# A change to a kernel

A Trainium2 kernel in Tile for eight cores. Each change is traced through the code before it is run; then its result is given, and at the end why.

## The inputs

From the reference program:

~~~python
kernel_name = 'mk_conv_attn_hybrid_d2_conv_nhwc128_r2_4745e6'
~~~

The reference program's inputs, by name, type and shape, before any split over the cores:

~~~text
x: bfloat16 [8, 32, 32, 64]
L0_conv_kernel: bfloat16 [3, 3, 64, 64]
L0_conv_bias: bfloat16 [64]
L0_conv_offset_w: bfloat16 [3, 3, 64, 18]
L0_conv_offset_b: bfloat16 [18]
L1_attn_Wq: bfloat16 [64, 64]
L1_attn_bq: bfloat16 [64]
L1_attn_Wk: bfloat16 [64, 64]
L1_attn_bk: bfloat16 [64]
L1_attn_Wv: bfloat16 [64, 64]
L1_attn_bv: bfloat16 [64]
L1_ffn_gate_w: bfloat16 [32, 64]
L1_ffn_gate_b: bfloat16 [32]
L1_ffn_weight1: bfloat16 [32, 65, 256]
L1_ffn_weight2: bfloat16 [32, 257, 64]
~~~

## The kernel

This version passes the check below.

~~~python
import contextlib
import numpy as np
import ml_dtypes
from concourse import bass, mybir
from concourse.libnrt import PhysicalAddress
from concourse.replica_groups import get_dma_mask_from_physical, logical_to_physical_core_id
ACT = mybir.ActivationFunctionType
ALU = mybir.AluOpType
AX = mybir.AxisListType
BF = mybir.dt.bfloat16
F32 = mybir.dt.float32
I32 = mybir.dt.int32
NA, NX = 6, 19
NPIX = NA * NX
NR = NA + NX
G1 = 18 + 4 * NR
G0 = 5 * NR
GW = 248
NT = 8
def input_shard_spec():
    return {"x": (("core_a", "core_b", "hbm"), None, None, None)}
def _tap_row(k):
    return 18 + NR * (k - 5) if k >= 5 else NR * k
def _consts():
    bf = ml_dtypes.bfloat16
    p = np.arange(128)
    maskq = np.where(p[None, :] > p[:, None], -1e12, 0.0)
    same = (p[None, :] % 32 == p[:, None] % 32).astype(np.float32)
    masks = np.concatenate([maskq, maskq.T, same], axis=1).astype(np.float32).astype(bf)
    sel = np.zeros((128, 9, 128), np.float32)
    coord = np.zeros((128, GW + 1024), np.float32)
    for o in range(18):
        coord[32 + o, o] = 1.0
    for k in range(9):
        r0 = _tap_row(k)
        kx = k % 3
        col0 = r0 if k >= 5 else G1 + r0
        for a in range(NA):
            sel[r0 + a, k, a * NX:(a + 1) * NX] = 1.0
            coord[0, col0 + a] = 2 - a
            coord[1, col0 + a] = 1.0
            coord[32 + 2 * k, col0 + a] = 1.0
        for xi in range(NX):
            sel[r0 + NA + xi, k, xi:NPIX:NX] = 1.0
            coord[0, col0 + NA + xi] = kx - 1 - xi
            coord[2, col0 + NA + xi] = 1.0
            coord[32 + 2 * k + 1, col0 + NA + xi] = 1.0
    pos = np.arange(1024)
    h, w = pos // 32, pos % 32
    coord[0, GW:] = 1.0
    coord[1, GW:] = h % 2
    coord[2, GW:] = np.where(w < 16, w, w - 13)
    coord[32:50, GW:] = 1.0
    return masks, sel.reshape(128, -1).astype(bf), coord.astype(bf)
REACH = 2.0
def _general_consts():
    p = np.arange(128)
    pos = np.arange(1024)
    hw = np.stack([pos // 32, pos % 32]).astype(np.float32)
    pick = np.zeros((64, 18, 128), np.float32)
    for r in range(18):
        pick[r, r] = 1.0
        pick[32 + r % 2, r] = 1.0
    base = np.zeros((128, 9, 9), np.float32)
    for k in range(9):
        for t in range(8):
            base[:, k, t] = k // 3 - 1 - (4 * t + p // 32)
        base[:, k, 8] = k % 3 - 1 - p % 32
    return hw, pick.reshape(64, -1), base.reshape(128, -1)
def _general_deform(tc, nc, t1, x_tok, gp, rep, crd, ones, cbias, kernel):
    PE, DVE, SC, GP, SY = nc.tensor, nc.vector, nc.scalar, nc.gpsimd, nc.sync
    d_hw, d_pick, d_base = (nc.inline_tensor(c, name=n) for c, n in zip(_general_consts(), ("c_hw", "c_pick", "c_base")))
    kf = kernel.rearrange("y x c f -> (y x) c f")
    with tc.tile_pool(name="gsb", bufs=1) as gb, tc.tile_pool(name="gwk", bufs=2) as gw, tc.psum_pool(name="gps", bufs=1) as gs:
        offs = gb.tile([64, 1024], F32, name="g_offs")
        DVE.memset(offs[:], 0.0)
        SY.dma_start(out=offs[32:34, :], in_=d_hw[:, :])
        zero = gb.tile([128, 512], BF, name="g_zero")
        DVE.memset(zero[:], 0.0)
        gn = gb.tile([64, 32, 32], BF, name="g_gn")
        DVE.tensor_copy(gn[:], gp[0:64, 3:35, 1:33])
        gnf = gn[:].rearrange("c h w -> c (h w)")
        for hf in range(2):
            D = gs.tile([128, 512], F32, name="g_D", tag="d0", bufs=2)
            r0 = 3 + 16 * hf
            PE.matmul(D[:], lhsT=crd[:, 0:128], rhs=crd[:, GW + 512 * hf:GW + 512 * hf + 512], start=True, stop=False)
            for ch in range(6):
                ky, xo = ch % 3, (0 if ch < 3 else 2)
                PE.matmul(D[:], lhsT=rep[:, ch, 0:128], rhs=gp[:, r0 + ky - 1:r0 + ky + 15, xo:xo + 32], start=False, stop=(ch == 5))
            DVE.tensor_copy(offs[0:18, hf * 512:(hf + 1) * 512], D[0:18, :])
        acc = gs.tile([128, NT, 64], F32, name="g_acc", tag="a", bufs=1)
        PE.matmul(acc[:], lhsT=ones[:, 0:128], rhs=cbias[:].unsqueeze(1).to_broadcast([128, NT, 64]), start=True, stop=True)
        DVE.tensor_add(t1[:], acc[:], x_tok[:, :, 0, :])
        with tc.For_i(0, 9, 1) as k:
            pick = gb.tile([64, 2, 128], F32, name="g_pick")
            SY.dma_start(out=pick[:].rearrange("r a n -> r (a n)"), in_=d_pick[:, bass.ds(k * 256, 256)])
            base = gb.tile([128, 9], F32, name="g_base")
            SY.dma_start(out=base[:], in_=d_base[:, bass.ds(k * 9, 9)])
            wk = gb.tile([64, 64], BF, name="g_wk")
            SY.dma_start(out=wk[:].unsqueeze(1), in_=kf[bass.ds(k, 1)].rearrange("k c f -> c k f"))
            def hat(D, bias, name):
                h = gw.tile([128, 512], F32, name=name)
                SC.activation(h[:], D[:], ACT.Abs, bias=bias)
                DVE.tensor_scalar(h[:], h[:], 1.0, 1.0, op0=ALU.min, op1=ALU.subtract)
                return h
            yp = gs.tile([128, NT, 64], F32, name="g_yp", tag="y", bufs=1)
            for t in range(NT):
                PE.matmul(yp[:, t, :], lhsT=gnf[:, t * 128:(t + 1) * 128], rhs=wk[:], start=True, stop=True)
            Y = gb.tile([128, NT, 64], BF, name="g_Y")
            DVE.tensor_copy(Y[:], yp[:])
            ac = gs.tile([128, NT, 64], F32, name="g_ac", tag="a", bufs=1)
            PE.matmul(ac[:], lhsT=zero[:, 0:128], rhs=zero[:], start=True, stop=False)
            for hf in range(2):
                Dd = []
                for a in range(2):
                    D = gs.tile([128, 512], F32, name=f"g_D{a}", tag=f"d{a}", bufs=2)
                    PE.matmul(D[:], lhsT=pick[:, a, :], rhs=offs[:, hf * 512:(hf + 1) * 512], start=True, stop=True)
                    Dd.append(D)
                hx = hat(Dd[1], base[:, 8:9], "g_hx")
                for t in range(NT):
                    hy = hat(Dd[0], base[:, t:t + 1], "g_hy")
                    Sg = gw.tile([128, 512], BF, name="g_S")
                    DVE.tensor_mul(Sg[:], hy[:], hx[:])
                    for j in range(4):
                        PE.matmul(ac[:, 4 * hf + j, :], lhsT=Sg[:, j * 128:(j + 1) * 128], rhs=Y[:, t, :], start=False,
                                  stop=(hf == 1 and t == NT - 1 and j == 3))
            DVE.tensor_add(t1[:], t1[:], ac[:])
def kernel(tc, ins, outs):
    nc = tc.nc
    PE, DVE, SC, GP, SY = nc.tensor, nc.vector, nc.scalar, nc.gpsimd, nc.sync
    masks, sel, coord = _consts()
    d_mask = nc.inline_tensor(masks, name="c_mask")
    d_sel = nc.inline_tensor(sel, name="c_sel")
    d_coord = nc.inline_tensor(coord, name="c_coord")
    out = outs[0][:]
    ins = {k: v[:] for k, v in ins.items()}
    with tc.tile_pool(name="sb", bufs=1) as sb, tc.tile_pool(name="wk", bufs=3) as wk:
        SC.preload_act_table_set("natural_log_exp_and_others")
        x_tok = sb.tile([128, NT, 2, 64], BF, name="x_tok")
        xs = ins["x"].rearrange("b h w c -> (b h w) c").rearrange("(j p) c -> p j c", p=128)
        SY.dma_start(out=x_tok[:, 0:4, 0, :], in_=xs[:, 0:4])
        SC.dma_start(out=x_tok[:, 4:8, 0, :], in_=xs[:, 4:8])
        ow = sb.tile([128, 6, 18], BF, name="ow")
        off_w = ins["L0_conv_offset_w"]
        SY.dma_start(out=ow[0:64, 0:3, :], in_=off_w[:, 0].rearrange("y c o -> c y o"))
        SY.dma_start(out=ow[64:128, 0:3, :], in_=off_w[:, 1].rearrange("y c o -> c y o"))
        SY.dma_start(out=ow[0:64, 3:6, :], in_=off_w[:, 2].rearrange("y c o -> c y o"))
        ident = sb.tile([128, 128], BF, name="ident")
        GP.memset(ident[:], 1.0)
        GP.affine_select(ident[:], ident[:], pattern=[[-1, 128]], compare_op=ALU.is_equal, fill=0.0, base=0, channel_multiplier=1)
        ident = ident[:]
        obr = sb.tile([64, 1], BF, name="obr")
        GP.dma_start(out=obr[32:50, :], in_=ins["L0_conv_offset_b"].unsqueeze(1))
        crd = sb.tile([128, GW + 1024], BF, name="crd")
        GP.dma_start(out=crd[:], in_=d_coord[:, :])
        prt = sb.tile([64, 2, 32, 2], F32, name="prt")
        GP.memset(prt[:], 1.0 / 2048)
        GP.affine_select(prt[:], prt[:], pattern=[[0, 2], [-2, 32], [0, 2]], compare_op=ALU.is_ge, fill=0.0, base=0, channel_multiplier=1)
        GP.affine_select(prt[:], prt[:], pattern=[[0, 2], [2, 32], [0, 2]], compare_op=ALU.is_ge, fill=0.0, base=1, channel_multiplier=-1)
        selt = sb.tile([128, 9, 128], BF, name="selt")
        SY.dma_start(out=selt[:], in_=d_sel[:, :].rearrange("p (k n) -> p k n", k=9))
        ones = sb.tile([128, 512], BF, name="ones")
        DVE.memset(ones[:], 1.0)
        nones = sb.tile([128, 128], BF, name="nones")
        DVE.memset(nones[:], -1.0)
        eps = sb.tile([128, 1], F32, name="eps")
        DVE.memset(eps[:], 1e-5)
        rep = sb.tile([128, 6, GW], BF, name="rep")
        DVE.memset(rep[64:128, 3:6, :], 0.0)
        DVE.memset(rep[:, :, G1 + G0:], 0.0)
        gp = sb.tile([128, 38, 34], BF, name="gp")
        DVE.memset(gp[:], 0.0)
        w2 = sb.tile([128, 2, 3, 64], BF, name="w2")
        DVE.memset(w2[:], 0.0)
        cbias = sb.tile([128, 64], BF, name="cbias")
        DVE.memset(cbias[:], 0.0)
        wqkv = sb.tile([128, 3, 64], BF, name="wqkv")
        DVE.memset(wqkv[64:128], 0.0)
        gwT = sb.tile([128, 32], BF, name="gwT")
        DVE.memset(gwT[64:128], 0.0)
        ker = ins["L0_conv_kernel"]
        w01 = sb.tile([128, 3, 64], BF, name="w01")
        for hf in range(2):
            SY.dma_start(out=w01[64 * hf:64 * hf + 64], in_=ker[hf].rearrange("x c f -> c x f"))
            SY.dma_start(out=w2[64 * hf:64 * hf + 64, hf], in_=ker[2].rearrange("x c f -> c x f"))
        SY.dma_start(out=cbias[0:1, :], in_=ins["L0_conv_bias"].unsqueeze(0))
        cb = sb.tile([128, 384], BF, name="cb")
        SY.dma_start(out=cb[:], in_=d_mask[:, :])
        maskq, maskk, same = cb[:, 0:128], cb[:, 128:256], cb[:, 256:384]
        for n, (a, b) in enumerate((("L1_attn_Wq", "L1_attn_bq"), ("L1_attn_Wk", "L1_attn_bk"), ("L1_attn_Wv", "L1_attn_bv"))):
            SY.dma_start(out=wqkv[0:64, n, :], in_=ins[a])
            SY.dma_start(out=wqkv[64:65, n, :], in_=ins[b].unsqueeze(0))
        gw = sb.tile([32, 64], BF, name="gw")
        for t in range(2):
            SY.dma_start(out=gw[16 * t:16 * t + 16], in_=ins["L1_ffn_gate_w"][t::2])
        gbr = sb.tile([128, 32], BF, name="gbr")
        SY.dma_start(out=gbr[64:65, :], in_=ins["L1_ffn_gate_b"].unsqueeze(0))
        w1t = sb.tile([128, 16, 256], BF, name="w1t")
        for t in range(2):
            SY.dma_start(out=w1t[64 * t:64 * t + 64], in_=ins["L1_ffn_weight1"][t::2, 0:64].rearrange("e d h -> d e h"))
        b1 = sb.tile([32, 256], BF, name="b1")
        for t in range(2):
            SY.dma_start(out=b1[16 * t:16 * t + 16], in_=ins["L1_ffn_weight1"][t::2, 64, :])
        w2t = sb.tile([128, 2, 32, 64], BF, name="w2t")
        for ch in range(2):
            SY.dma_start(out=w2t[:, ch], in_=ins["L1_ffn_weight2"][:, ch * 128:(ch + 1) * 128, :].rearrange("e p o -> p e o"))
        b2 = sb.tile([32, 64], BF, name="b2")
        for t in range(2):
            SY.dma_start(out=b2[16 * t:16 * t + 16], in_=ins["L1_ffn_weight2"][t::2, 256, :])
        def replicate(eng, dst, src):
            P = src.shape[0]
            eng.tensor_copy(dst[:, :, 0:18], src)
            for c0, k0, nk in ((18, 5, 4), (G1, 0, 5)):
                v = dst[:, :, c0:c0 + nk * NR].rearrange("p n (k r) -> p n k r", k=nk)
                s = src[:, :, 2 * k0:2 * (k0 + nk)].rearrange("p n (k t) -> p n k t", t=2)
                eng.tensor_copy(v[:, :, :, 0:NA], s[:, :, :, 0:1].to_broadcast([P, 3, nk, NA]))
                eng.tensor_copy(v[:, :, :, NA:NR], s[:, :, :, 1:2].to_broadcast([P, 3, nk, NX]))
        replicate(GP, rep[:, 0:3], ow[:, 0:3])
        replicate(DVE, rep[0:64, 3:6], ow[0:64, 3:6])
        obf = sb.tile([64, 1], F32, name="obf")
        GP.tensor_copy(obf[32:50], obr[32:50])
        crm = GP.tensor_scalar(crd[32:50, 0:GW], crd[32:50, 0:GW], obf[32:50], None, op0=ALU.mult)
        ev = [sb.tile([128, 7, 256], BF, name=f"ev{h}") for h in range(2)]
        nT = sb.tile([128, 1024], BF, name="nT")
        n2T = sb.tile([128, 1024], BF, name="n2T")
        with tc.issue_after(crm.ins):
            for z in (nT, n2T):
                GP.memset(z[64:128, :], 0.0)
                GP.memset(z[64:65, :], 1.0)
        S = sb.tile([NPIX, 9, 1024], BF, name="S")
        win = sb.tile([128, 66, 64], BF, name="win")
        lnh = [sb.tile([128, 1024], BF, name=f"lnh{g}") for g in range(2)]
        gh = sb.tile([128, 39 * NX], BF, name="gh")
        GP.memset(gh[:, 38 * NX:], 0.0)
        t1 = sb.tile([128, NT, 64], F32, name="t1")
        far = sb.tile([18, 1024], BF, name="far")
        farb = sb.tile([128, 1], BF, name="farb")
        fari = sb.tile([1, 1], I32, name="fari")
        vaug = sb.tile([128, NT, 65], BF, name="vaug")
        t2 = sb.tile([128, NT, 64], BF, name="t2")
        t2T = sb.tile([64, 1024], BF, name="t2T")
        n1 = sb.tile([128, NT, 64], BF, name="n1")
        n2 = sb.tile([128, NT, 64], BF, name="n2")
        uT = sb.tile([128, 1024], BF, name="uT")
        Msb = sb.tile([128, 128], BF, name="Msb")
        wT = sb.tile([64, 2, 65], BF, name="wT")
        cand = sb.tile([32, 4, 8], F32, name="cand")
        samef = sb.tile([128, 128], F32, name="samef")
        onesf = sb.tile([128, 64], F32, name="onesf")
        pld = sb.tile([128, 32], BF, name="pld")
        eye2 = sb.tile([128, 64], BF, name="eye2")
        ot4 = sb.tile([128, 4, 32], BF, name="ot4")
        own = sb.tile([128, 2, 16], F32, name="own")
        Abig = sb.tile([128, 4, 256], BF, name="Abig")
        with tc.issue_after(crm.ins):
            GP.memset(vaug[:, :, 64:65], 1.0)
            GP.memset(Msb[:], 0.0)
            GP.tensor_copy(gwT[64:65, :].rearrange("p (t m) -> p t m", t=2), gbr[64:65, :].rearrange("p (m t) -> p t m", t=2))
            GP.tensor_copy(samef[:], same)
            GP.memset(onesf[:], 1.0)
            GP.memset(pld[:], 0.0)
            GP.tensor_copy(eye2[0:64], ident[0:64, 0:64])
            GP.tensor_copy(eye2[64:128], ident[64:128, 64:128])
            GP.memset(own[:], 0.0)
            for t in range(2):
                GP.memset(own[64 * t:64 * t + 64, t], 1.0)
            GP.memset(Abig[:], 0.0)
            for e in ev:
                GP.memset(e[:], 0.0)
        def rstd(dst, var):
            SC.activation(dst, var, ACT.Ln, bias=eps[:])
            SC.activation(dst, dst, ACT.Exp, scale=-0.5)
        mxs = sb.tile([128, NT, 2], F32, name="mxs")
        dms = sb.tile([128, NT, 128], BF, name="dms")
        def moments(hf):
            a = 4 * hf
            mvt = wk.tile([128, 4, 2], F32, name="lnmv")
            rs = wk.tile([128, 4], F32, name="lnrs")
            sts = [wk.tile([128, 6], F32, name="lnst", bufs=4) for i in range(4)]
            for i in range(5):
                if i < 4:
                    DVE.bn_stats(sts[i][:], t1[:, a + i])
                if i:
                    DVE.bn_aggr(mvt[:, i - 1], sts[i - 1][:])
            rstd(rs[:], mvt[:, :, 1])
            return mvt, rs
        def normed(hf, mvt, rs):
            a = 4 * hf
            if hf:
                nb = wk.tile([128, 4], F32, name="lnnb")
                DVE.scalar_tensor_tensor(nb[:], mvt[:, :, 0], -1.0, rs[:], op0=ALU.mult, op1=ALU.mult)
            for i in range(4):
                if i == 1 and hf:
                    SC.activation(n1[:, a + i], t1[:, a + i], ACT.Identity, bias=nb[:, i:i + 1], scale=rs[:, i:i + 1])
                else:
                    (GP if i == 3 else DVE).tensor_scalar(n1[:, a + i], t1[:, a + i], mvt[:, i, 0:1], rs[:, i:i + 1], op0=ALU.subtract, op1=ALU.mult)
        def flip(hf, bank):
            a = 4 * hf
            tp = bank([64, 512], BF, "tp")
            for i in range(4):
                PE.transpose(tp[:, i * 128:(i + 1) * 128], n1[:, a + i], ident)
            DVE.tensor_copy(nT[0:64, hf * 512:(hf + 1) * 512], tp[:])
        def queries(hf, bank):
            for n, c0 in enumerate((768, 512) if hf else (256, 0)):
                up = bank([128, 256], F32, "up")
                PE.matmul(up[:], lhsT=Msb[:], rhs=nT[:, c0:c0 + 256], start=True, stop=True)
                (SC.copy if hf or n else DVE.tensor_copy)(uT[:, c0:c0 + 256], up[:])
        def values(hf, bank):
            a, b = 4 * hf, 4 * hf + 4
            vp = bank([128, 4, 64], F32, "vp")
            for i in range(4):
                PE.matmul(vp[:, i, :], lhsT=nT[:, (a + i) * 128:(a + i + 1) * 128], rhs=wqkv[:, 2, :], start=True, stop=True)
            SC.copy(vaug[:, a:b, 0:64], vp[:])
        scs = {}
        def peak(q, bank, part=None):
            nk = q + 1
            if not part:
                scs[q] = bank([128, 1024], F32, "sc")
            sc = scs[q]
            for n, c in enumerate(range(0, nk, 4)):
                if part not in (None, n):
                    continue
                ce = min(c + 4, nk)
                PE.matmul(sc[:, c * 128:ce * 128], lhsT=uT[:, q * 128:(q + 1) * 128], rhs=nT[:, c * 128:ce * 128], start=True, stop=(q >= ce))
                if q < ce:
                    PE.matmul(sc[:, q * 128:ce * 128], lhsT=ident, rhs=maskq, start=False, stop=True)
            if part != 0:
                DVE.tensor_reduce(mxs[:, q, 0:1], sc[:, 0:nk * 128], axis=AX.X, op=ALU.max)
        def diag(q):
            SC.activation(dms[:, q], ident, ACT.Copy, scale=mxs[:, q, 0:1])
        def early(bank, mom):
            normed(0, *mom)
            flip(0, bank)
            queries(0, bank)
        with tc.psum_pool(name="psA", bufs=1) as ps:
            def bank(shape, dt, name, tag="v", bufs=2):
                return ps.tile(shape, dt, name=name, tag=tag, bufs=bufs)
            def warm(n, src):
                wm = bank([128, 512], F32, "wm", "c", 1)
                for _ in range(n):
                    PE.matmul(wm[:], lhsT=ones[:, 0:128], rhs=src, start=True, stop=True)
            warm(6, ones[:])
            xsq = sb.tile([128, NT, 64], BF, name="xsq")
            for hf in range(2):
                a, b = 4 * hf, 4 * hf + 4
                SC.activation(xsq[:, a:b], x_tok[:, a:b, 0, :], ACT.Square)
                DVE.tensor_copy(x_tok[:, a:b, 1, :], x_tok[:, a:b, 0, :])
            xTa = bank([128, 12, 32], BF, "xTa", "x", 1)
            xTb = bank([128, 20, 32], BF, "xTb", "d", 2)
            sums = bank([64, 2], F32, "sums")
            for j in range(NT):
                PE.matmul(sums[:, 0:1], lhsT=x_tok[:, j, 0, :], rhs=ones[:, 0:1], start=(j == 0), stop=(j == NT - 1))
            for j in range(NT):
                sqm = PE.matmul(sums[:, 1:2], lhsT=xsq[:, j], rhs=ones[:, 0:1], start=(j == 0), stop=(j == NT - 1))
            mv = sb.tile([64, 2], F32, name="mv")
            DVE.tensor_copy(mv[:], sums[:])
            gst = bank([128, 2], F32, "gst")
            gmm = PE.matmul(gst[:], lhsT=prt[:].rearrange("p a b c -> p (a b c)"), rhs=mv[:], start=True, stop=True)
            with tc.issue_after(sqm.ins):
                warm(2, ones[:])
            for j in range(NT):
                PE.transpose(xTa[:, 4 * j:4 * j + 4] if j < 3 else xTb[:, 4 * j - 12:4 * j - 8], x_tok[:, j].rearrange("p a c -> p (a c)"), ident)
            gm = sb.tile([128, 4], F32, name="gm")
            DVE.tensor_copy(gm[:, 0:1], gst[:, 0:1])
            DVE.scalar_tensor_tensor(gm[:, 1:2], gm[:, 0:1], gm[:, 0:1], gst[:, 1:2], op0=ALU.mult, op1=ALU.subtract)
            SC.activation(gm[:, 2:3], gm[:, 1:2], ACT.Ln, bias=eps[:], scale=-1.0)
            SC.activation(gm[:, 2:3], gm[:, 2:3], ACT.Exp, scale=-0.5)
            DVE.scalar_tensor_tensor(gm[:, 3:4], gm[:, 0:1], -1.0, gm[:, 2:3], op0=ALU.mult, op1=ALU.mult)
            with tc.issue_after(gmm.ins):
                warm(7, ones[:])
            for p0, xo in ((0, 1), (64, 0)):
                pr = slice(p0, p0 + 64)
                SC.activation(gp[pr, 3:15, xo:xo + 32], xTa[pr], ACT.Identity, bias=gm[pr, 3:4], scale=gm[pr, 2:3])
                DVE.tensor_scalar(gp[pr, 15:35, xo:xo + 32], xTb[pr], gm[pr, 0:1], gm[pr, 2:3], op0=ALU.subtract, op1=ALU.mult)
            def offsets(hf):
                cs = slice(hf * 512, (hf + 1) * 512)
                for g, c0 in enumerate((G1, 0)):
                    D = bank([128, 512], F32, "D", "d", 2)
                    r0 = 3 + 16 * hf
                    PE.matmul(D[:], lhsT=crd[:, c0:c0 + 128], rhs=crd[:, GW + 512 * hf:GW + 512 * hf + 512], start=True, stop=False)
                    for ch in range(6):
                        ky = ch % 3
                        xo = 0 if ch < 3 else 2
                        PE.matmul(D[:], lhsT=rep[:, ch, c0:c0 + 128],
                                  rhs=gp[:, r0 + ky - 1:r0 + ky + 15, xo:xo + 32], start=False, stop=(ch == 5))
                    mn = wk.tile([128, 512], F32, name="mn")
                    dc = wk.tile([128, 512], F32, name="dc")
                    DVE.tensor_scalar(dc[:].bitcast(I32), D[:].bitcast(I32), 0x7FFFFFFF, None, op0=ALU.bitwise_and)
                    DVE.tensor_scalar(mn[:], dc[:], 1.0 - 2.0 ** -24, None, op0=ALU.min)
                    SC.activation(lnh[g][:, cs], mn[:], ACT.Ln, bias=1.0, scale=-1.0)
                    if g == 1:
                        GP.tensor_scalar(far[:, cs], dc[0:18, :], REACH, None, op0=ALU.is_gt)
            def windows(q0, q1):
                for q in range(q0, q1):
                    n = min(8, 33 - q * 8)
                    wp = bank([128, 8, 128], BF, "wp", "x", 1)
                    for i in range(n):
                        r = q * 8 + i
                        PE.transpose(wp[:, i, :], gh[:, r * NX:r * NX + 128], ident)
                    DVE.tensor_copy(win[:, q * 16:q * 16 + 2 * n, :].rearrange("p a b -> p (a b)"), wp[:, 0:n, :].rearrange("p a b -> p (a b)"))
            val01 = sb.tile([128, NT, 3, 128], BF, name="val01")
            val2 = sb.tile([128, 4, 3, 128], BF, name="val2")
            Sv = S[:].rearrange("q k (h w) -> q k h w", h=32)
            def sampling(hf, ks=range(9)):
                cs = slice(hf * 512, (hf + 1) * 512)
                for k in ks:
                    L = bank([128, 512], F32, "L", "l", 2)
                    PE.matmul(L[:], lhsT=selt[:, k, :], rhs=lnh[k // 5][:, cs], start=True, stop=True)
                    SC.activation(S[:, k, cs], L[0:NPIX, :], ACT.Exp)
            def gather_conv(hf):
                cps = bank([128, 4, 64], F32, "cps", "c", 1)
                PE.matmul(cps[:], lhsT=ones[:, 0:128], rhs=cbias[:].unsqueeze(1).to_broadcast([128, 4, 64]), start=True, stop=False)
                def sample(dst, po, t, ky):
                    dv = dst[po:po + 64].rearrange("c x (b w) -> c x b w", b=4)
                    for ii in range(2):
                        i = 2 * t + ii
                        for j in range(2):
                            PE.matmul(dv[:, :, 2 * ii:2 * ii + 2, 16 * j:16 * j + 16], lhsT=win[0:NPIX, (2 * i + ky) * 2 + j, :],
                                      rhs=Sv[:, 3 * ky:3 * ky + 3, 2 * i:2 * i + 2, 16 * j:16 * j + 16], start=True, stop=True)
                for t in range(4 * hf, 4 * hf + 4):
                    v01 = bank([128, 3, 128], F32, "v01")
                    for ky in range(2):
                        sample(v01, 64 * ky, t, ky)
                    (SC.copy if hf and t % 2 else DVE.tensor_copy)(val01[:, t], v01[:])
                    for kx in range(3):
                        PE.matmul(cps[:, t - 4 * hf, :], lhsT=val01[:, t, kx, :], rhs=w01[:, kx, :], start=False, stop=False)
                for s in (2 * hf, 2 * hf + 1):
                    v2 = bank([128, 3, 128], F32, "v2", "d", 2)
                    for t in (2 * s, 2 * s + 1):
                        sample(v2, 64 * (t % 2), t, 2)
                    (SC.copy if hf else DVE.tensor_copy)(val2[:, s], v2[:])
                    for t in (2 * s, 2 * s + 1):
                        for kx in range(3):
                            PE.matmul(cps[:, t - 4 * hf, :], lhsT=val2[:, s, kx, :], rhs=w2[:, t % 2, kx, :], start=False, stop=(kx == 2 and t % 4 == 3))
                a, b = 4 * hf, 4 * hf + 4
                DVE.tensor_add(t1[:, a:b], cps[:], x_tok[:, a:b, 0, :])
            gh3 = gh[:, 0:38 * NX].rearrange("p (h w) -> p h w", w=NX)
            offsets(0)
            DVE.tensor_copy(gh3[0:64], gp[0:64, :, 1:1 + NX])
            DVE.tensor_copy(gh3[64:128], gp[64:128, :, 13:13 + NX])
            windows(0, 5)
            sampling(0)
            offsets(1)
            gather_conv(0)
            xbank = lambda shape, dt, name: bank(shape, dt, name, "x", 1)
            for n in range(2):
                wtp = xbank([64, 65], BF, "wtp")
                PE.transpose(wtp[:], wqkv[0:65, n, :], ident[0:65, 0:65])
                DVE.tensor_copy(wT[:, n, :], wtp[:])
            gtp = xbank([64, 32], BF, "gtp")
            PE.transpose(gtp[:], gw[:], ident[0:32, 0:32])
            DVE.tensor_copy(gwT[0:64, :], gtp[:])
            mps = xbank([65, 65], F32, "mps")
            PE.matmul(mps[:], lhsT=wT[:, 0, :], rhs=wT[:, 1, :], start=True, stop=True)
            DVE.tensor_scalar_mul(Msb[0:65, 0:65], mps[:], 0.125)
            sampling(1, range(7))
            with tc.high_priority():
                mom = moments(0)
            sampling(1, (7, 8))
            nfar = bank([128, 2], F32, "nfar", "c", 1)
            for j in range(NT):
                PE.matmul(nfar[:, 0:1], lhsT=far[:, j * 128:(j + 1) * 128], rhs=ones[0:18, 0:1], start=(j == 0), stop=(j == NT - 1))
            DVE.tensor_copy(farb[:], nfar[:, 0:1])
            PE.matmul(nfar[0:1, 1:2], lhsT=farb[:], rhs=ones[:, 0:1], start=True, stop=True)
            DVE.tensor_scalar_min(fari[:], nfar[0:1, 1:2], 1.0)
            flag = nc.values_load(fari[:], min_val=0, max_val=1)
            with tc.high_priority():
                early(lambda shape, dt, name: bank(shape, dt, name, "l", 2), mom)
            gather_conv(1)
        with tc.If(flag > 0):
            _general_deform(tc, nc, t1, x_tok, gp, rep, crd, ones, cbias, ker)
            with tc.psum_pool(name="gps2", bufs=1) as ps2:
                early(lambda shape, dt, name: ps2.tile(shape, dt, name=name, tag="g", bufs=2), moments(0))
        with tc.psum_pool(name="psB", bufs=1) as ps:
            def mbank(shape, dt, name):
                return ps.tile(shape, dt, name=name, tag="m", bufs=2)
            def sbank(shape, dt, name):
                return ps.tile(shape, dt, name=name, tag="s", bufs=2)
            pTs = {}
            tf = sb.tile([128, NT, 64], F32, name="tf")
            mv2 = sb.tile([128, NT, 2], F32, name="mv2")
            rs2 = sb.tile([128, NT], F32, name="rs2")
            def weigh(q, part=None):
                nk = q + 1
                if not part:
                    pTs[q] = wk.tile([128, NT, 128], BF, name="pT", bufs=8)
                pT = pTs[q]
                for c in range(0, nk, 4):
                    if part not in (None, c // 4):
                        continue
                    ce = min(c + 4, nk)
                    st = ps.tile([128, 4, 128], F32, name="st", tag="t", bufs=2)
                    PE.matmul(st[:, 0:ce - c, :], lhsT=nones[:], rhs=dms[:, q].unsqueeze(1).to_broadcast([128, ce - c, 128]), start=True, stop=False)
                    for kt in range(c, ce):
                        PE.matmul(st[:, kt - c, :], lhsT=nT[:, kt * 128:(kt + 1) * 128], rhs=uT[:, q * 128:(q + 1) * 128], start=False, stop=(kt != q and kt == ce - 1))
                        if kt == q:
                            PE.matmul(st[:, kt - c, :], lhsT=ident, rhs=maskk, start=False, stop=True)
                    SC.activation(pT[:, c:ce, :], st[:, 0:ce - c, :], ACT.Exp)
            def weigh_whole(q):
                nk = q + 1
                pTs[q] = pT = wk.tile([128, NT, 128], BF, name="pT", bufs=8)
                st = sbank([128, NT, 128], F32, "stw")
                for c in range(0, nk, 4):
                    ce = min(c + 4, nk)
                    PE.matmul(st[:, c:ce, :], lhsT=nones[:], rhs=dms[:, q].unsqueeze(1).to_broadcast([128, ce - c, 128]), start=True, stop=False)
                    for kt in range(c, ce):
                        PE.matmul(st[:, kt, :], lhsT=nT[:, kt * 128:(kt + 1) * 128], rhs=uT[:, q * 128:(q + 1) * 128], start=False, stop=(kt != q and kt == ce - 1))
                        if kt == q:
                            PE.matmul(st[:, kt, :], lhsT=ident, rhs=maskk, start=False, stop=True)
                SC.activation(pT[:, 0:nk, :], st[:, 0:nk, :], ACT.Exp)
            os = {}
            def attend(a, m=2, tiles=None):
                if a not in os:
                    os[a] = mbank([128, m, 65], F32, "o")
                o = os[a]
                for q in tiles or range(a + m - 1, a - 1, -1):
                    for kt in range(q + 1):
                        PE.matmul(o[:, q - a, :], lhsT=pTs[q][:, kt, :], rhs=vaug[:, kt, :], start=(kt == 0), stop=(kt == q))
            def settle(a, m=2):
                o = os[a]
                rc = wk.tile([128, m], F32, name=f"rc{m}")
                sts = [wk.tile([128, 6], F32, name="lnst2", bufs=8) for _ in range(m)]
                DVE.reciprocal(rc[:], o[:, :, 64])
                for i in range(m - 1, -1, -1):
                    DVE.scalar_tensor_tensor(tf[:, a + i], o[:, i, 0:64], rc[:, i:i + 1], t1[:, a + i], op0=ALU.mult, op1=ALU.add)
                for i in range(m - 1, -1, -1):
                    DVE.bn_stats(sts[i][:], tf[:, a + i])
                for i in range(m - 1, -1, -1):
                    DVE.bn_aggr(mv2[:, a + i], sts[i][:])
            def spin(n, w=512, tag="t", bufs=2):
                wm = ps.tile([128, 512], F32, name="wm", tag=tag, bufs=bufs)
                for _ in range(n):
                    PE.matmul(wm[:, 0:w], lhsT=ones[:, 0:128], rhs=ones[:, 0:w], start=True, stop=True)
            def scale(a, eng, tiles=(0, 1)):
                for q in (a + i for i in tiles):
                    eng.tensor_scalar(n2[:, q], tf[:, q], mv2[:, q, 0:1], rs2[:, q:q + 1], op0=ALU.subtract, op1=ALU.mult)
            def spread(a, m=2):
                rstd(rs2[:, a:a + m], mv2[:, a:a + m, 1])
            def turn(a):
                c = a // 2
                tp = ps.tile([64, 256], BF, name="tp2", tag="t", bufs=2)
                for i in range(2):
                    PE.transpose(tp[:, i * 128:(i + 1) * 128], n2[:, a + i], ident)
                SC.copy(n2T[0:64, c * 256:(c + 1) * 256], tp[:])
            def route(a):
                c = a // 2
                PE.matmul(LG[32 * c:32 * c + 32, :], lhsT=gwT[:], rhs=n2T[:, c * 256:(c + 1) * 256], start=True, stop=True)
            def best(c):
                DVE.max(cand[:, c], LG[32 * c:32 * c + 32, :])
            with tc.manual_schedule(engines={mybir.EngineType.PE, mybir.EngineType.DVE, mybir.EngineType.Activation, mybir.EngineType.Pool}):
                mvt, rs = moments(1)
                peak(3, sbank)
                normed(1, mvt, rs)
                diag(3)
                values(0, mbank)
                peak(2, sbank)
                spin(3)
                flip(1, mbank)
                weigh(3)
                diag(2)
                peak(1, sbank)
                queries(1, mbank)
                peak(0, sbank)
                peak(7, sbank)
                diag(1)
                diag(0)
                values(1, mbank)
                weigh(2)
                peak(6, sbank)
                diag(7)
                weigh(1)
                weigh(0)
                peak(5, sbank)
                diag(6)
                weigh(7, 0)
                weigh(7, 1)
                peak(4, sbank)
                diag(5)
                weigh(6, 0)
                diag(4)
                attend(0, 4)
                settle(0, 4)
                weigh(6, 1)
                weigh_whole(5)
                attend(6, 2, (7,))
                weigh_whole(4)
                attend(6, 2, (6,))
                settle(6)
                spread(0, 4)
                GP.tensor_copy(t2[:, 0:4], tf[:, 0:4])
                scale(2, GP)
                scale(0, GP, (0,))
                spin(1)
                attend(4)
                t2p = [mbank([64, 512], BF, "t2p")]
                for q in range(4):
                    PE.transpose(t2p[0][:, q * 128:(q + 1) * 128], t2[:, q], ident)
                spin(2)
                spread(6)
                SC.copy(t2T[:, 0:512], t2p[0][:])
                settle(4)
                GP.tensor_copy(t2[:, 4:8], tf[:, 4:8])
                scale(6, DVE)
                scale(0, DVE, (1,))
                spread(4)
                turn(2)
                turn(6)
                LG = ps.tile([128, 256], F32, name="LG", tag="s", bufs=2)
                turn(0)
                route(2)
                scale(4, DVE)
                route(6)
                turn(4)
                route(0)
                route(4)
                t2p.append(mbank([64, 512], BF, "t2p"))
                for q in range(4):
                    PE.transpose(t2p[1][:, q * 128:(q + 1) * 128], t2[:, 4 + q], ident)
                fin = sb.tile([128, NT, 64], BF, name="fin")
                top = sb.tile([128, 8], F32, name="top")
                DVE.max(top[:], LG[:])
                for c in range(4):
                    DVE.tensor_copy(cand[:, c], top[32 * c:32 * c + 32])
                lgs = sb.tile([128, 256], F32, name="lgs")
                SC.copy(lgs[:], LG[:])
                SC.copy(t2T[:, 512:1024], t2p[1][:])
                yps = [ps.tile([128, 4, 64], F32, name=f"yp{h}", tag="t", bufs=2) for h in range(2)]
                t2v = t2T[:].rearrange("c (p j) -> c j p", j=8)
                zz = sbank([128, 64], F32, "zz")
                zr, zps = zz[0:64, 0:32], zz[:, 32:33]
                hps = mbank([128, 2, 32], F32, "hps")
                for ch in range(2):
                    PE.matmul(hps[:, ch], lhsT=b1[:, ch * 128:(ch + 1) * 128], rhs=ident[0:32, 0:32], start=(ch == 0), stop=False)
                for j in range(NT):
                    PE.matmul(yps[j // 4][:, j % 4, :], lhsT=t2v[:, j], rhs=ident[0:64, 0:64], start=(j % 4 == 0), stop=False)
                cf = cand[:].rearrange("p c k -> p (c k)")
                m8 = sb.tile([32, 8], F32, name="m8")
                DVE.max(m8[:], cf)
                nmx = sb.tile([128, 1], F32, name="nmx")
                for c in range(4):
                    if c % 2:
                        GP.tensor_scalar(nmx[32 * c:32 * c + 32], m8[:, 0:1], -1.0, None, op0=ALU.mult)
                    else:
                        SC.mul(nmx[32 * c:32 * c + 32], m8[:, 0:1], -1.0)
                rc8 = sb.tile([32, 32], F32, name="rc8")
                DVE.match_replace(rc8[:], m8[:], cf, -3e38)
                s128 = sb.tile([128, 8], F32, name="s128")
                for c in range(4):
                    DVE.scalar_tensor_tensor(s128[32 * c:32 * c + 32], rc8[:, 8 * c:8 * c + 8], 2e38, cand[:, c], op0=ALU.add, op1=ALU.max)
                E = sb.tile([128, 256], F32, name="E")
                Z = sb.tile([128, 1], F32, name="Z")
                SC.activation(E[:], lgs[:], ACT.Exp, bias=nmx[:], accum_out=Z[:])
                R = sb.tile([128, 256], F32, name="R")
                DVE.match_replace(R[:], s128[:], lgs[:], -3e38)
                A = sb.tile([128, 256], BF, name="A")
                DVE.scalar_tensor_tensor(A[:], R[:], -2e38, E[:], op0=ALU.is_lt, op1=ALU.mult)
                Zd = sb.tile([128, 32], F32, name="Zd")
                GP.tensor_scalar(Zd[:], samef[:, 0:32], Z[:], None, op0=ALU.mult)
                At = sb.tile([128, 2, 4, 32], BF, name="At")
                PE.matmul(zps, lhsT=samef[:], rhs=Z[:], start=True, stop=True)
                atp = sbank([128, 2, 1024], BF, "atp")
                for i in range(2):
                    PE.transpose(atp[:, i, 0:128], A[:, i * 128:(i + 1) * 128], ident)
                PE.matmul(zr, lhsT=onesf[:], rhs=Zd[:], start=True, stop=True)
                DVE.tensor_copy(At[:].rearrange("p i c e -> p i (c e)"), atp[:, :, 0:128])
                rzr = sb.tile([64, 32], F32, name="rzr")
                DVE.reciprocal(rzr[:], zr)
                rZ = sb.tile([128, 1], F32, name="rZ")
                DVE.reciprocal(rZ[:], zps)
                for c in range(4):
                    GP.tensor_copy(Abig[32 * c:32 * c + 32, c], A[32 * c:32 * c + 32])
                pp = mbank([64, 32], F32, "pp")
                for n, j in enumerate((0, 2, 4, 6, 1, 3, 5, 7)):
                    PE.matmul(pp[:], lhsT=n2[:, j], rhs=At[:, j % 2, j // 2, :], start=(n == 0), stop=(n == NT - 1))
                for t in range(2):
                    DVE.tensor_mul(pld[64 * t:64 * t + 64, 16 * t:16 * t + 16], pp[:, 16 * t:16 * t + 16], rzr[:, 16 * t:16 * t + 16])
                for ch in range(2):
                    for m in range(16):
                        PE.matmul(hps[:, ch, m::16], lhsT=w1t[:, m, ch * 128:(ch + 1) * 128], rhs=pld[:, m::16], start=False, stop=(ch == 1 and m == 15))
                hm = sb.tile([128, 2, 32], BF, name="hm")
                SC.activation(hm[:], hps[:], ACT.Gelu)
                op = sbank([128, 64], F32, "op")
                PE.matmul(op[:], lhsT=same[0:32, :], rhs=b2[:], start=True, stop=False)
                opt = sbank([128, 16, 2], F32, "opt")
                for m in range(16):
                    for ch in range(2):
                        PE.matmul(opt[:, m, :], lhsT=w2t[:, ch, 2 * m:2 * m + 2, :].rearrange("p e f -> p (e f)"), rhs=hm[:, ch, m::16], start=(ch == 0), stop=(ch == 1))
                DVE.tensor_mul(ot4[:].rearrange("p c (t m) -> p c t m", t=2), opt[:].rearrange("p m t -> p t m").unsqueeze(1).to_broadcast([128, 4, 2, 16]),
                               own[:].unsqueeze(1).to_broadcast([128, 4, 2, 16]))
                PE.matmul(op[:], lhsT=ot4[:].rearrange("p c e -> p (c e)"), rhs=eye2[:], start=False, stop=True)
                oe = sb.tile([128, 64], BF, name="oe")
                DVE.tensor_scalar_mul(oe[:], op[:], rZ[:])
                for j in range(NT):
                    PE.matmul(yps[j // 4][:, j % 4, :], lhsT=Abig[:].rearrange("e c (p j) -> e j (c p)", j=8)[:, j], rhs=oe[:], start=False, stop=(j % 4 == 3))
                DVE.tensor_copy(fin[:, 0:4], yps[0][:])
                SC.copy(fin[:, 4:8], yps[1][:])
        of = out.rearrange("b h w c -> b (h w c)").rearrange("b (p f) -> p b f", p=128)
        SY.dma_start(out=of[:, 0, :], in_=fin[:].rearrange("p j c -> p (j c)"))
        with tc.collective(replica_groups=[list(range(8))], shared_outs=[e[:] for e in ev], sems=4) as cc:
            for arm in tc.SwitchCoreId([mybir.EngineType.Pool]):
                first = arm.logical - arm.logical % 8
                cores = [logical_to_physical_core_id(first + r, arm.node_id_4) for r in range(8)]
                me = arm.logical % 8
                root = PhysicalAddress.from_phys(cores[0], node_id=arm.node_id_4)
                mask = [get_dma_mask_from_physical(c, cores[0]) for c in cores]
                if not me:
                    cc.wait_entry_barrier(synchronizes=[e[:] for e in ev])
                for h in range(2):
                    if me:
                        cc.remote_dma(ev[h][:, me - 1, :], fin[:, 4 * h:4 * h + 4].rearrange("p j c -> p (j c)"), remote_sem=cc.sems[2 * h + (me > 3)],
                                      pid=root.pnc, routing_id=root.rid, dma_engine_mask=mask[me])
                    else:
                        for g, (a, b) in enumerate(((1, 4), (4, 8))):
                            cc.wait_inc(cc.sems[2 * h + g], sum(bin(m).count("1") for m in mask[a:b]), acquire=[ev[h][:, a - 1:b - 1]])
            for h in range(2):
                for g, (a, b) in enumerate(((1, 4), (4, 8))):
                    (SY, SC)[g].dma_start(out=of[:, a:b, h * 256:(h + 1) * 256], in_=ev[h][:, a - 1:b - 1])
~~~

## The check

Each version is built for the chip and then run in the instruction-level simulator with its race detector on. The run must end, and the outputs must be finite and agree with the reference within bounds. A version can fail by a data race, a semaphore race, a deadlock, NaN or inf, wrong values, a read of memory that it has not written, or a refusal by the build. The simulator fills memory that was never written with NaN and refuses most reads of bytes that still belong to an earlier tile. Tile gives a tile its slot at its first write; tiles of one tag take their slots in the order in which the code first writes them, while other ready work may be reordered; a deadlock over slots is found when the kernel is built. The race detector takes semaphore waits and drains, with what follows from them, as order. Queue order serves between TensorE's matmuls and transposes, except in the row-tile case below; on another engine it does not order a compute instruction's write after an earlier compute instruction's read, whatever the distance. It also counts as data races, when nothing orders them, two engines on one PSUM bank and 32-partition quadrant, reads included; two matmuls from different row tiles of one tiling mode into one bank and quadrant; and two Pool instructions in which different Q7 cores both read or both write the same 16 partitions, the cores being counted from each operand's start partition. A wait on an engine's compute instruction covers its earlier compute instructions. Most reads of SBUF or PSUM bytes last written under another tensor's name are refused, padding included.

## Change 1, to the kernel above

~~~diff
--- before.py
+++ after.py
@@ -161,8 +161,6 @@
         SY.dma_start(out=selt[:], in_=d_sel[:, :].rearrange("p (k n) -> p k n", k=9))
         ones = sb.tile([128, 512], BF, name="ones")
         DVE.memset(ones[:], 1.0)
-        nones = sb.tile([128, 128], BF, name="nones")
-        DVE.memset(nones[:], -1.0)
         eps = sb.tile([128, 1], F32, name="eps")
         DVE.memset(eps[:], 1e-5)
         rep = sb.tile([128, 6, GW], BF, name="rep")
@@ -227,6 +225,7 @@
             for z in (nT, n2T):
                 GP.memset(z[64:128, :], 0.0)
                 GP.memset(z[64:65, :], 1.0)
+            GP.memset(nT[96:97, :], 1.0)
         S = sb.tile([NPIX, 9, 1024], BF, name="S")
         win = sb.tile([128, 66, 64], BF, name="win")
         lnh = [sb.tile([128, 1024], BF, name=f"lnh{g}") for g in range(2)]
@@ -270,8 +269,7 @@
         def rstd(dst, var):
             SC.activation(dst, var, ACT.Ln, bias=eps[:])
             SC.activation(dst, dst, ACT.Exp, scale=-0.5)
-        mxs = sb.tile([128, NT, 2], F32, name="mxs")
-        dms = sb.tile([128, NT, 128], BF, name="dms")
+        mxs = sb.tile([128, NT, 2], BF, name="mxs")
         def moments(hf):
             a = 4 * hf
             mvt = wk.tile([128, 4, 2], F32, name="lnmv")
@@ -326,8 +324,10 @@
                     PE.matmul(sc[:, q * 128:ce * 128], lhsT=ident, rhs=maskq, start=False, stop=True)
             if part != 0:
                 DVE.tensor_reduce(mxs[:, q, 0:1], sc[:, 0:nk * 128], axis=AX.X, op=ALU.max)
-        def diag(q):
-            SC.activation(dms[:, q], ident, ACT.Copy, scale=mxs[:, q, 0:1])
+        def row(q):
+            r = scs[q][0:1, 0:128]
+            PE.matmul(r, lhsT=mxs[:, q, 0:1], rhs=ident, start=True, stop=True)
+            SC.mul(uT[96:97, q * 128:(q + 1) * 128], r, -1.0)
         def early(bank, mom):
             normed(0, *mom)
             flip(0, bank)
@@ -490,9 +490,8 @@
                         continue
                     ce = min(c + 4, nk)
                     st = ps.tile([128, 4, 128], F32, name="st", tag="t", bufs=2)
-                    PE.matmul(st[:, 0:ce - c, :], lhsT=nones[:], rhs=dms[:, q].unsqueeze(1).to_broadcast([128, ce - c, 128]), start=True, stop=False)
                     for kt in range(c, ce):
-                        PE.matmul(st[:, kt - c, :], lhsT=nT[:, kt * 128:(kt + 1) * 128], rhs=uT[:, q * 128:(q + 1) * 128], start=False, stop=(kt != q and kt == ce - 1))
+                        PE.matmul(st[:, kt - c, :], lhsT=nT[:, kt * 128:(kt + 1) * 128], rhs=uT[:, q * 128:(q + 1) * 128], start=(kt == c), stop=(kt != q and kt == ce - 1))
                         if kt == q:
                             PE.matmul(st[:, kt - c, :], lhsT=ident, rhs=maskk, start=False, stop=True)
                     SC.activation(pT[:, c:ce, :], st[:, 0:ce - c, :], ACT.Exp)
@@ -502,9 +501,8 @@
                 st = sbank([128, NT, 128], F32, "stw")
                 for c in range(0, nk, 4):
                     ce = min(c + 4, nk)
-                    PE.matmul(st[:, c:ce, :], lhsT=nones[:], rhs=dms[:, q].unsqueeze(1).to_broadcast([128, ce - c, 128]), start=True, stop=False)
                     for kt in range(c, ce):
-                        PE.matmul(st[:, kt, :], lhsT=nT[:, kt * 128:(kt + 1) * 128], rhs=uT[:, q * 128:(q + 1) * 128], start=False, stop=(kt != q and kt == ce - 1))
+                        PE.matmul(st[:, kt, :], lhsT=nT[:, kt * 128:(kt + 1) * 128], rhs=uT[:, q * 128:(q + 1) * 128], start=(kt == c), stop=(kt != q and kt == ce - 1))
                         if kt == q:
                             PE.matmul(st[:, kt, :], lhsT=ident, rhs=maskk, start=False, stop=True)
                 SC.activation(pT[:, 0:nk, :], st[:, 0:nk, :], ACT.Exp)
@@ -551,37 +549,36 @@
                 mvt, rs = moments(1)
                 peak(3, sbank)
                 normed(1, mvt, rs)
-                diag(3)
+                row(3)
                 values(0, mbank)
                 peak(2, sbank)
                 spin(3)
                 flip(1, mbank)
-                weigh(3)
-                diag(2)
+                row(2)
                 peak(1, sbank)
                 queries(1, mbank)
+                weigh(3)
                 peak(0, sbank)
                 peak(7, sbank)
-                diag(1)
-                diag(0)
+                row(1)
+                row(0)
+                weigh(2)
                 values(1, mbank)
-                weigh(2)
                 peak(6, sbank)
-                diag(7)
                 weigh(1)
                 weigh(0)
+                row(7)
                 peak(5, sbank)
-                diag(6)
                 weigh(7, 0)
+                row(6)
                 weigh(7, 1)
                 peak(4, sbank)
-                diag(5)
-                weigh(6, 0)
-                diag(4)
+                row(5)
                 attend(0, 4)
                 settle(0, 4)
-                weigh(6, 1)
+                weigh(6)
                 weigh_whole(5)
+                row(4)
                 attend(6, 2, (7,))
                 weigh_whole(4)
                 attend(6, 2, (6,))
~~~

### Trace

1. Hunks in order.
- `nones` is removed: SBUF [128,128] BF and its DVE memset.
- `GP.memset(nT[96:97, :], 1.0)` is added after the `nT`/`n2T` loop.
- `mxs` goes from F32 to BF, and `dms` is removed.
- `diag(q)` is replaced by `row(q)`: a PE matmul into `scs[q][0:1, 0:128]` (PSUM, tag "s"), then `SC.mul` into `uT[96:97, q*128:...]`.
- `weigh` and `weigh_whole` lose the `nones`/`dms` matmul, and the first `kt` matmul of a chunk gets `start=(kt == c)`.
- The schedule is rearranged: `diag` calls become `row` calls at new places, `weigh(3)` and `weigh(2)` move, and the split `weigh(6, 0/1)` becomes `weigh(6)`.

2. Removed names. `nones` and `dms` were used only in `diag`, `weigh` and `weigh_whole`, and each of those uses is deleted. No dangling reference remains.

3. The new memset of row 96. `GP.memset(z[64:128, :], 0.0)` writes partitions 64-127, so counted from its start, core 2 writes 96-111. `GP.memset(nT[96:97, :], 1.0)` starts at 96, so core 0 writes there. Is this a Pool race? The Trainium skill (GPSIMD engine reference) says that consecutive Pool instructions are no barrier between Q7 cores and that a semaphore wait is needed. The two writes overlap in the same tile `nT`, so a WAW dependency is visible in the access history and Tile supplies the wait. The overlap is tracked by bytes, not hidden state. Closed.

4. Who else sees row 96 as 1.0? `queries` multiplies `Msb` (rows 65-127 zero, from `GP.memset(Msb[:], 0.0)`) by `nT`, so it adds 0. `values` uses `wqkv[:, 2, :]`, whose rows 64-127 were zeroed and only row 64 filled. Also 0. `flip` writes only `nT[0:64]`, so the row survives, also after the `tc.If` path.

5. Row 96 of `uT`. `queries` writes all 128 partitions, with row 96 equal to 0 because `Msb` columns 65-127 are zero. `queries(0)` in `early` covers columns 0-511 before any `row`; `queries(1)` covers 512-1023 and is written before `row(7)`. `peak(q)` must see 0 in row 96 of its own 128 columns. Every `peak(q)` precedes `row(q)` in the code, so it does. Each `weigh(q)` comes after `row(q)`: 3, 2, 1, 0, 7, 6, 5, 4 all hold. The product then gains `1.0 * (-max)` per query column, which is the shift the removed matmul gave. Values agree.

6. Operands of `row`. `lhsT=mxs[:, q, 0:1]` is [128,1] BF, `ident` is [128,128] BF, and the output is [1,128] F32: `out[0, n] = mxs[n]`. ScalarE reads PSUM partition 0 and writes SBUF partition 96 in bf16, both quadrant starts. Writing bf16 to SBUF is not under the PSUM narrow-write rule. `mxs` in BF is the output of a max reduction, which selects rather than accumulates, so a low-precision accumulation check has no sum to object to. The rounded maximum is used for every key of a query, so it cancels in the division by `o[:, :, 64]`.

7. The accumulation flags. For `c=0`, q=3: kt=0 has start=True, kt=1,2,3 have start=False at disjoint columns. The Trainium skill (PSUM page) says that `first_mm` clears the bits of the whole bank on the quadrants written, and that a later matmul overwrites where the bit is clear. Thus kt=1..3 overwrite, and the `maskk` matmul at kt=q adds. With q=4, c=4: kt=4 starts and the mask adds. For `weigh_whole(5)`, c=0 and c=4 fall in separate 2 KiB banks of the two-bank tile, each with its own start. Correct.

8. Lifetime of the score tiles. In the old text the last access to `scs[q]` was the `tensor_reduce` in `peak(q)`. Now `row(q)` writes and reads `scs[q][0:1, 0:128]`, so the tile lives until that `SC.mul`. `sbank` gives tag "s" with `bufs=2`, each [128,1024] F32, 4096 bytes, two banks. Tags "m" (2 banks), "s" (4) and "t" (2) fill the eight banks, so there is no third slot. Does every `sbank` first write find a slot whose old tile is finished? Walk the list, slots A and B:
- `peak(3)` takes A; `row(3)` ends it.
- `peak(2)` takes B; `row(2)` ends it.
- `peak(1)` takes A, after `row(3)`: good.
- `peak(0)` takes B, after `row(2)`: good.
- `peak(7)` needs the next slot. A holds sc(1) and B holds sc(0). `row(1)` and `row(0)` are written after `peak(7)`:
~~~
peak(0, sbank)
peak(7, sbank)
row(1)
row(0)
~~~
Neither tile is finished when `peak(7)` first writes.

9. Can this resolve by reordering? The section is `with tc.manual_schedule(engines={... PE, DVE, Activation, Pool})`, which names the engines whose order is taken from the code. `row(1)`'s first instruction is a PE matmul, and `peak(7)`'s first write is also a PE matmul, earlier in that order. The `peak(7)` matmul waits for the release of sc(1); that release depends on all accessors, including `row(1)`'s matmul and its `SC.mul`. The `row(1)` matmul sits behind `peak(7)` on PE. That is a cycle. Were PE free to reorder, `row(1)` would be ready work and would break it, since it touches `uT[96:97, 128:256]` and `mxs[:, 1]` only; the manual order removes that way out.

10. The later score and `weigh_whole` slots. `peak(6)` would come after `row(0)`, `peak(5)` after `row(7)`, `peak(4)` after `row(6)`, `weigh_whole(5)` after `row(5)`, and `weigh_whole(4)` after `row(4)`. These all close, so among these places the one bad one is `peak(7)` before `row(1)`. Tag "t" has `weigh`, `spin` and `turn` tiles, whose ScalarE reads follow them in the code or which have no reader at all, and last the two `yps` tiles: no cycle. The `pT` pool has 8 slots for 8 queries.

11. Weighing. The arithmetic, flags and new operands hold on the printed lines, and the Pool memset is ordered by its overlap. The slot cycle of step 9 does not depend on timing: it follows from three live "s" tiles with two slots and a fixed PE order, and it is met when the kernel is built. The remaining doubt is whether `manual_schedule` really pins PE order; its body is not printed. A refusal of the bf16 maximum is a smaller possibility. The forecast is a deadlock over the "s" slots.

Verdict before the run: it deadlocks (chance of passing: 6 in 100).

### Result

The version deadlocked.

~~~text
concourse.bass_interp.DeadlockException: Deadlock detected!
Tile sc_1046 (needed by I-1047, InstMatmult from kernel.py::322) is waiting for a slot of tag 's' of pool 'psB' (bufs=2); all of that tag's slots are held by sc_1024, sc_1042.
If the tiles on a line above must be live at the same time, raise bufs= for their tag or give some of them another tag.
Core 0, ins I-1048, InstMatmult from kernel.py::322 deadlocked waiting for instruction I-1047, InstMatmult from kernel.py::322 to start in instruction I-1048
Core 0, ins I-1049, InstMatmult from kernel.py::324 deadlocked waiting for instruction I-1048, InstMatmult from kernel.py::322 to start in instruction I-1049
Core 0, ins I-1049, InstMatmult from kernel.py::324 deadlocked waiting for instruction I-1047, InstMatmult from kernel.py::322 to start in instruction I-1049
Core 0, ins I-1050, InstTensorReduce from kernel.py::326 deadlocked waiting for instruction I-1048, InstMatmult from kernel.py::322 to complete in instruction I-1050
Core 0, ins I-1050, InstTensorReduce from kernel.py::326 deadlocked waiting for instruction I-1047, InstMatmult from kernel.py::322 to complete in instruction I-1050
Core 0, ins I-1050, InstTensorReduce from kernel.py::326 deadlocked waiting for instruction I-1049, InstMatmult from kernel.py::324 to complete in instruction I-1050
Core 0, ins I-1051, InstMatmult from kernel.py::329 deadlocked waiting for instruction I-1049, InstMatmult from kernel.py::324 to start in instruction I-1051
Core 0, ins I-1052, InstActivation from kernel.py::330 deadlocked waiting for instruction I-1051, InstMatmult from kernel.py::329 to complete in instruction I-1052
Core 0, ins I-1053, InstMatmult from kernel.py::329 deadlocked waiting for instruction I-1051, InstMatmult from kernel.py::329 to start in instruction I-1053
Core 0, ins I-1054, InstActivation from kernel.py::330 deadlocked waiting for instruction I-1053, 
~~~

## Trying a fix

Steps 8 and 9 found this fault: `sc_1046` is the tile of `peak(7)`, its first write I-1047 at line 322, and `row(1)`, I-1051 at line 329, stands behind it. A repair can finish the tile of `peak(1)` first, so `row(1)` moves ahead of `peak(7)`.

~~~diff
--- before.py
+++ after.py
@@ -560,6 +560,6 @@
                 weigh(3)
                 peak(0, sbank)
+                row(1)
                 peak(7, sbank)
-                row(1)
                 row(0)
                 weigh(2)
~~~

With `row(1)` first, only the tile of `peak(0)` is still live at `peak(7)`, so a slot comes free. Each later "s" tile up to that of `weigh_whole(4)` also finds one finished: rows 0, 7, 6, 5 and 4 precede `peak(6)`, `peak(5)`, `peak(4)`, `weigh_whole(5)` and `weigh_whole(4)`. No space is added. The deadlock may have hidden a value error or a Pool race on row 96, but steps 3 to 7 hold and make that unlikely. Chance of passing: 88 in 100.

The patched version passed the check.

The run confirms that finishing the tile of `peak(1)` first removes the deadlock, and that the rest of the change, row 96 and the bf16 maximum included, passes with it; the patched version was not run on a chip. The patch cures the fault for the check. It gives up only that the `peak(7)` matmuls stand ahead of `row(1)` on PE, an order that two slots could not carry with `row(0)` behind `peak(7)` too. Every other part of the change is kept.

## Why change 1 failed

The rule, from the message and borne out by the repair: a slot is free only when all accessors of its tile are done, and ordered PE work cannot pass a blocked matmul. Before the change `diag` read `ident` and `mxs` and not the score tile, so that tile was finished at the `tensor_reduce` in `peak(q)`, and `peak(7)` could stand directly behind `peak(0)`.

On a chip. The build stops while the instructions are being ordered, so no program exists and nothing reaches a chip.

The trace in hindsight. The forecast was right, and by the real cause: step 8 decided it by walking the "s" slots to `peak(7)`, and step 9 closed the cycle on PE order. One clause is false: step 9 says that `row(1)` touches `uT[96:97, 128:256]` and `mxs[:, 1]` only, but it also reads `ident` and writes and reads `scs[1][0:1, 0:128]`, as step 8 says, and that access is what holds the slot. The conclusion of step 9 does not depend on the clause. Step 9 rested on the unprinted body of `manual_schedule`; the message settles it, since I-1051 waits for I-1049 to start. Step 10's claim that the other places close is borne out by the patched version, whose pass also agrees with steps 3 to 7 on the memset of row 96, the bf16 maximum and the start flags.

To carry over. When a change adds a later access to a tile of a rotating tag inside a manually ordered section, walk that tag's slots in code order and check that neither a tile's new last access nor anything it waits for is ordered behind the first write that needs its slot.
